# A change to a kernel

A Trainium2 kernel in raw Bass. Each change is traced through the code before it is run; then its result is given, and at the end why.

## The inputs

The reference program's inputs, by name, type and shape:

~~~text
L0_attn_x: float32 [2, 1024, 128]
L0_attn_miu_x: float32 [1, 1, 128]
L0_attn_lambda_: float32 [5, 1, 1, 128]
L0_attn_A_lora: float32 [128, 160]
L0_attn_B_lora: float32 [5, 32, 128]
L0_attn_td_miu: float32 [1, 1, 128]
L0_attn_td_A: float32 [128, 64]
L0_attn_td_B: float32 [64, 128]
L0_attn_u: float32 [2, 64]
L0_attn_Wr: float32 [128, 128]
L0_attn_Wk: float32 [128, 128]
L0_attn_Wv: float32 [128, 128]
L0_attn_Wg: float32 [128, 128]
L0_attn_Wo: float32 [128, 128]
L0_attn_gn_gamma: float32 [128]
L0_attn_gn_beta: float32 [128]
L0_ffn_router_w: float32 [128, 16]
L0_ffn_w1: float32 [16, 128, 256]
L0_ffn_b1: float32 [16, 256]
L0_ffn_w2: float32 [16, 256, 128]
L0_ffn_b2: float32 [16, 128]
L0_c: float32 [2, 128]
L0_wmod: float32 [128, 768]
L1_attn_Wq: float32 [128, 512]
L1_attn_Wk: float32 [128, 512]
L1_attn_Wv: float32 [128, 512]
L1_attn_Wo: float32 [512, 128]
L1_ffn_gate_w: float32 [8, 128]
L1_ffn_w1: float32 [8, 128, 704]
L1_ffn_w2: float32 [8, 704, 128]
L1_ffn_w3: float32 [8, 128, 704]
L1_c: float32 [2, 128]
L1_wmod: float32 [128, 768]
~~~

## The kernel

This version passes the check below. Parts that the changes do not touch are left out, as marked.

~~~python
from contextlib import ExitStack
import numpy as np
import concourse.bass as bass
from concourse import mybir
F32 = mybir.dt.float32
I32 = mybir.dt.int32
U32 = mybir.dt.uint32
ALU = mybir.AluOpType
ACT = mybir.ActivationFunctionType
AX = mybir.AxisListType
P = 128
BATCH, SEQ, C = 2, 1024, 128
CHUNKS = SEQ // P
TILES = BATCH * CHUNKS
LN_EPS = 1e-5
RW_HEADS, RW_DIM = 2, 64
LORA = 32
MIXES = 5
TD_RANK = 64
LEAF = 32
GN_EPS = 1e-5 * RW_HEADS
LEVELS = 7
E0, F0 = 16, 256
EXTRA0 = (BATCH * SEQ - 1) // P
OVER0 = E0 * P
# ... lines 26 to 31 stand in the diff
GROUPS = HL_HEADS * HL_DIM // P
HPG = P // HL_DIM
GAMMA = 0.99
E1, E1_LIVE, F1 = 8, 4, 704
FULL1 = F1 // P
# ... lines 37 to 42 left out
WIDE1 = (UNITS1 - E1_LIVE) // 2 - EARLY1
NARROW1 = UNITS1 + E1_LIVE - 1 - 2 * (WIDE1 + EARLY1)
TABLE1 = WIDE1 + NARROW1
TILES1 = EARLY1 + TABLE1
ALL1 = TILES1 + E1_LIVE
SLOTS1 = E1_LIVE * CAP1 + -(-NARROW1 // 2) * T1
PAY = C + 4
MAIN1 = FULL1 * P
EXPERT1 = 2 * F1 + (FULL1 + 1) * C
def shape_constants():
# ... lines 53 to 55 left out
    parts["ident"] = (row == col)
# ... lines 57 to 74 left out
    parts["pair"] = 2 * (row + SEQ * np.repeat(np.arange(BATCH), 2) - P) + np.tile(np.arange(2), BATCH)
# ... lines 76 to 82 left out
CONST_AT, _ = shape_constants()
CONST_COLS = max(b for _, b in CONST_AT.values())
def bass_adaln_stack(nc, t, out):
    ctx = ExitStack()
    with ctx:
        def sb(name, shape, dt=F32):
            return ctx.enter_context(nc.sbuf_tensor(name, shape, dt))
        def sem(name):
            return ctx.enter_context(nc.semaphore(name))
        const = sb("const", [P, CONST_COLS])
        def cst(name):
            a, b = CONST_AT[name]
            return const[:, a:b]
# ... lines 96 to 102 left out
        bank = [quad[:, i, :] for i in range(4)]
        bank.append(None)
        pair = ctx.enter_context(nc.psum_tensor("pair", [P, 1024], F32))
        bank[4] = ctx.enter_context(nc.psum_tensor("bank6", [P, 512], F32))
# ... lines 107 to 109 left out
        s_w1 = sem("s_w1")
# ... lines 111 to 114 left out
        t["moe1_w"] = nc.dram_tensor("moe1_w", (E1_LIVE, P, EXPERT1), F32, kind="Internal").ap()
        t["moe0_slots"] = nc.dram_tensor("moe0_slots", (SLOTS, PAY0), F32, kind="Internal").ap()
        s_w2 = sem("s_w2")
        mv0 = sb("mv0", [P, TILES, 2])
        rstd0 = sb("rstd0", [P, TILES])
        h_pay = sb("h_pay", [P, TILES, PAY0])
        h_all = h_pay[:, :, 0:C]
        router = sb("router", [P, E0])
        s_router = sem("s_router")
        gate = sb("g_gate", [P, E1_LIVE])
        gate_rows = sb("g_gate_rows", [P, E1_LIVE, C])
        s_gate = sem("s_gate1")
        yt = sb("e_yt", [P, TILES, C])
        weight = sb("router_weight", [P, TILES])
        slot0 = sb("slot_of_token", [P, TILES], U32)
        s_back = [sem(f"s_back{c}") for c in range(CHUNKS)]
        mx0 = sb("r_mx", [P, TILES, 8])
        oh0 = sb("r_oh", [P, TILES, E0])
# ... lines 133 to 149 stand in the diff
def rwkv_parameters(t):
    return {
        "lamb": ([P, MIXES], t["lambda_cols"]),
        "miu": ([P, 1], t["miu_col"]),
# ... lines 154 to 161 left out
        "td_b": ([TD_RANK, C], t["L0_attn_td_B"]),
        "wT": ([P, 5, C], t["rwkv_wT"].rearrange("w k n -> k w n")),
    }
USED0 = {"lora": ("miu", "a_lora"), "mix": ("lamb", "b_pad", "b_last"), "project": ("td_a", "wT", "td_b", "td_miu"),
# ... lines 166 to 172 stand in the diff
        def sem(name):
            return nc.alloc_semaphore(name)
        cT = sb("cT", [P, 2, BATCH])
        eT = sb("eT", [P, 2, BATCH])
# ... lines 177 to 180 left out
        stats = sb("stats", [P, TILES, 6])
        shift0 = sb("minus_mean_rstd", [P, TILES])
        s_c, s_ident, s_const = sem("s_c"), sem("s_ident"), sem("s_const")
        s_wmod = [sem("s_wmod0"), sem("s_wmod1")]
        s_x0, s_x, s_w0 = sem("s_x0"), sem("s_x"), {n: sem("s_w0_" + n) for n in USED0}
        s_exp, s_silu, s_cols, s_colv = sem("s_exp"), sem("s_silu"), sem("s_cols"), sem("s_colv")
# ... lines 187 to 266 left out
        s_gate = sem("s_gate")
# ... lines 268 to 270 left out
        h_bc = h_all.rearrange("p (b c) n -> p b c n", b=BATCH)
# ... lines 272 to 275 left out
        idx = sb("r_idx", [P, TILES, 8], U32)
        lg = sb("r_lg", [P, TILES, E0])
        WIDEST = (BATCHES[0][1] - BATCHES[0][0]) * BATCH + 1
# ... lines 279 to 281 left out
        places = sb("r_places", [P, TILES, E0])
        slotf = sb("r_slotf", [P, TILES])
        new_i = sb("r_new_i", [P, E0], I32)
        new = sb("r_new", [P, len(BATCHES), E0 + 1])
# ... lines 286 to 288 left out
        to_over = sb("r_to_over", [P, E0])
        mx_bc = mx[:, :, :].rearrange("p (b c) n -> p b c n", b=BATCH)
        slot_bc = slot[:, :].rearrange("p (b c) -> p b c", b=BATCH)
        s_rxt, s_rht, s_rlog, s_rmx, s_ridx = sem("s_rxt"), sem("s_rht"), sem("s_rlog"), sem("s_rmx"), sem("s_ridx")
# ... lines 293 to 298 stand in the diff
        def halves(a, m):
            return a[:, :].rearrange("p (k h e) -> p k h e", h=2, e=1 << m)
        def per(a, m):
            return a[:, :].rearrange("p (k h) -> p k h", h=2)
# ... lines 303 to 306 left out
        def _(sp):
# ... lines 308 to 310 left out
            sp.dma_start(const[:, 0:2 * P], t["const"][:, 0:2 * P]).then_inc(s_ident, 16)
# ... lines 312 to 314 left out
            for b in range(BATCH):
                sp.dma_start(x_bc[:, b, 1:, :], x_rows[:, b, 1:, :]).then_inc(s_x, 16)
            sp.dma_start(const[:, 2 * P:], t["const"][:, 2 * P:]).then_inc(s_const, 16)
            sp.wait_ge(s_w0["project"], 16 * 4)
            sp.wait_ge(s_x, 16 * BATCH)
            sp.wait_ge(s_const, 16)
            sp.dma_start(router[:, :], t["L0_ffn_router_w"]).then_inc(s_router, 16)
            sp.dma_start(gate[:, :], t["gate_cols"]).then_inc(s_gate1, 16)
            for n in "qkv":
                sp.dma_start(W1[n][:, :], t["L1_attn_W" + n]).then_inc(s_w1, 16)
            turned_wo = t["L1_attn_Wo"].rearrange("(j p) n -> p j n", p=P)
            sp.dma_start(W1["o"][HL_DIM:P, :, :], turned_wo[0:P - HL_DIM]).then_inc(s_w1, 16)
            sp.dma_start(W1["o"][0:HL_DIM, :, :], turned_wo[P - HL_DIM:P]).then_inc(s_w1, 16)
# ... lines 328 to 333 left out
            for e in range(E1_LIVE):
# ... lines 335 to 338 left out
            sp.dma_start(staged[TAIL1:P, :, 2 * F1 + MAIN1:],
                         blank[TAIL1:P, 0:1, 0:C].to_broadcast([P - TAIL1, E1_LIVE, C])).then_inc(s_w2, 16)
            sp.dma_start(t["moe0_slots"][0:USED_ROWS, :].rearrange("(q p) n -> p q n", p=P),
                         blank[:, 0:1, 0:C].to_broadcast([P, USED_ROWS // P, C])).then_inc(s_slab, 16)
            sp.dma_start(wall[:, :, :], t["experts0"].rearrange("e p n -> p e n")).then_inc(s_wall, 16)
# ... lines 344 to 349 stand in the diff
            eng.wait_ge(s_gT, i + 1)
        def steps(eng, front, step, tail):
            front()
            step(0, 0, True, False)
# ... lines 354 to 360 left out
        def _(dve):
# ... lines 362 to 366 left out
            dve.wait_ge(s_exp, 1)
            dve.tensor_scalar(eT[:, :, :], eT[:, :, :], 1.0, None, ALU.add).then_inc(s_silu, 1)
            dve.wait_ge(s_silu, 1)
            dve.reciprocal(eT[:, :, :], eT[:, :, :]).then_inc(s_silu, 1)
# ... lines 371 to 427 left out
            def gate(n):
                dve.scalar_tensor_tensor(out=gT[:, :], in0=eg[:, :], scalar=1.0, in1=bank[0][:, N:2 * N], op0=ALU.add,
                                         op1=ALU.mult).then_inc(s_gate, 1)
            def front():
# ... lines 432 to 437 left out
                dve.wait_ge(s_x, 16 * BATCH)
# ... lines 439 to 496 left out
            def chosen(k, tiles):
                for c in tiles:
# ... lines 499 to 502 left out
                    dve.max(mx_bc[:, c % BATCH, c // BATCH, :], source(k, c)).then_inc(s_rmx, 1)
                for c in tiles:
                    dve.wait_ge(s_rmx, c + 1)
                    dve.max_index(idx[:, c, :], mx_bc[:, c % BATCH, c // BATCH, :], source(k, c)).then_inc(s_ridx, 1)
            def one_hot(k):
# ... lines 508 to 511 left out
                dve.tensor_tensor(oh[:, at, :], cst("iota16")[:, None, :].to_broadcast([P, count, E0]),
                                  idf[:, at, None].to_broadcast([P, count, E0]), ALU.is_equal).then_inc(s_roh, 1)
            def place_of(k):
# ... lines 515 to 520 left out
                dve.scalar_tensor_tensor(out=new_i[:, :], in0=ranked[:, count, :], scalar=float(P), in1=full_k[:, :],
                                         op0=ALU.add, op1=ALU.subtract).then_inc(s_place, 1)
                dve.tensor_tensor(beyond[:, here, :], ranked, full_k[:, None, :].to_broadcast([P, count + 1, E0]),
                                  ALU.is_ge).then_inc(s_place, 1)
                dve.wait_ge(s_place, k * 10 + 1)
                dve.tensor_scalar(new_i[:, :], new_i[:, :], 7, None, ALU.logical_shift_right).then_inc(s_place, 1)
                dve.wait_ge(s_place, k * 10 + 3)
                dve.tensor_copy(new[:, k, 1:], new_i[:, :]).then_inc(s_place, 1)
                dve.wait_ge(s_place, k * 10 + 4)
                dve.tensor_tensor_scan(ends[:, k, :], cst("ones")[:, 0:E0 + 1], new[:, k, :], 0.0, ALU.mult,
                                       ALU.add).then_inc(s_place, 1)
                dve.wait_ge(s_place, k * 10 + 5)
                dve.scalar_tensor_tensor(out=delta[:, :], in0=ends[:, k, 0:E0], scalar=float(P), in1=over_k[:, :],
                                         op0=ALU.mult, op1=ALU.add).then_inc(s_place, 1)
                dve.wait_ge(s_place, k * 10 + 6)
                dve.tensor_tensor(shift[:, here, :], beyond[:, here, :],
                                  delta[:, None, :].to_broadcast([P, count + 1, E0]), ALU.mult).then_inc(s_place, 1)
                dve.wait_ge(s_place, k * 10 + 7)
                dve.tensor_tensor(target[:, here, :], shift[:, here, :], ranked, ALU.add).then_inc(s_place, 1)
                dve.wait_ge(s_place, k * 10 + 8)
                dve.tensor_tensor(places[:, at, :], target[:, 0:count, :], oh[:, at, :], ALU.mult).then_inc(s_place, 1)
                dve.wait_ge(s_place, k * 10 + 9)
                dve.tensor_reduce(slotf[:, at], places[:, at, :], AX.X, ALU.add).then_inc(s_place, 1)
            def next_of(k):
# ... lines 545 to 548 left out
                dve.tensor_copy(new[:, k + 1, 0:1], ends[:, k, E0:]).then_inc(s_next, 1)
# ... lines 550 to 552 left out
                dve.tensor_scalar(to_over[:, :], full_at[:, :], -1.0, float(OVER0), ALU.mult, ALU.add).then_inc(s_next, 1)
# ... lines 554 to 556 left out
            def step(i, q, prepare, tail):
# ... lines 558 to 563 left out
                for m in lv:
# ... lines 565 to 570 left out
                    dve.tensor_tensor(halves(rl[m + 1], m)[:, :, 1], halves(rl[m], m)[:, :, 1],
                                      tp[:, :, 0:1].to_broadcast([P, N >> (m + 1), 1 << m]), ALU.mult).then_inc(s_r, 1)
# ... lines 573 to 604 left out
                for k in range(4):
                    rows = slice(k * LEAF, (k + 1) * LEAF)
                    dve.tensor_copy(att[rows, :, rows], leafs[rows, :, :]).then_inc(s_att, 1)
# ... lines 608 to 626 left out
                place_of(2)
                next_of(2)
            def route_last(n, q):
                chosen(3, range(14, 16))
                one_hot(3)
# ... lines 632 to 637 stand in the diff
            def difference(n):
                pool.wait_ge(s_ht, n * 2 + 2)
                pool.wait_ge(s_carry, n + 1)
                pool.tensor_tensor(dxa[:, :, :], hT[:, :, 0:P], hT[:, :, 1:], ALU.subtract).then_inc(s_dxa, 1)
# ... lines 642 to 645 left out
            def deviations(c0, c1):
                pool.wait_ge(s_var, BATCH * c1)
                count = 2 * ((FIRST, NEXT, REST).index((c0, c1)))
# ... lines 649 to 652 left out
            def shifts(c0, c1):
                done = 2 * ((FIRST, NEXT, REST).index((c0, c1)) - 1)
# ... lines 655 to 676 left out
            def gated_heads(n, q):
                pool.wait_ge(s_z, n + 1)
                pool.wait_ge(s_gate, n + 1)
# ... lines 680 to 692 left out
            def slots_of(k):
                a, b = BATCHES[k]
                pool.wait_ge(s_place, k * 10 + 10)
                pool.tensor_copy(slot_bc[:, :, a:b].rearrange("p b c -> p c b"), place_cb[:, a:b, :]).then_inc(s_slot, 1)
                if k == 0:
                    pool.wait_ge(s_slab, 16)
                pool.wait_ge(s_slot, k + 1)
            def send(tiles):
                for n in tiles:
                    c = n % BATCH * CHUNKS + n // BATCH
                    pool.indirect_dma_start(out=t["moe0_slots"], out_offset=bass.IndirectOffsetOnAxis(
                        ap=slot[:, c:c + 1], axis=0), in_=h_all[:, c, :], in_offset=None).then_inc(s_sent, 16)
            def step(i, q, prepare, tail):
# ... lines 706 to 728 left out
                if i == CHUNKS - 2:
                    slots_of(0)
                    send(range(0, 2))
                if i == CHUNKS - 1:
                    send(range(2, 6))
                if tail:
                    moe_deviation(i - 1, 1 - q)
            def send_first(n, q):
                send(range(6, 8))
            def send_second(n, q):
                slots_of(1)
                send(range(8, 9))
            def send_third(n, q):
                send(range(9, 10))
            def send_last(n, q):
                send(range(10, 12))
                slots_of(2)
                send(range(12, 14))
                slots_of(3)
                send(range(14, 16))
            steps(pool, front, step, (send_first, deviation, send_second, gated_heads, send_third, add, moe_deviation,
                                      send_last))
            pool.wait_ge(s_iter, CHUNKS + 1)
        @block.scalar
        def _(act):
            sources = rwkv_parameters(t)
            def load(group):
# ... lines 756 to 760 left out
            act.activation(eT[:, :, :], cT[:, :, :], ACT.Exp, scale=-1.0).then_inc(s_exp, 1)
# ... lines 762 to 765 left out
            def modulate(n):
                act.wait_ge(s_xt, n + 1)
                act.wait_ge(s_carry, n + 1)
                for b in range(BATCH):
                    act.activation(hT[:, b, 1:], bank[1][:, b * P:(b + 1) * P], ACT.Identity,
                                   bias=mod_col[:, 0, 0, b:b + 1], scale=mod_col[:, 0, 1, b:b + 1]).then_inc(s_ht, 1)
            def norm(n):
                act.wait_ge(s_shift, 2 if n < NEXT[1] else 4)
                for b in range(BATCH):
                    c = n + b * CHUNKS
                    act.activation(xn[:, b, :], x_bc[:, b, n, :], ACT.Identity, bias=shift0[:, c:c + 1],
                                   scale=rstd[:, c:c + 1]).then_inc(s_xn, 1)
            def doubled(n, q, src, dst, plain):
                a, d = halves(src[q][0], 0), halves(dst, 0)
                act.activation(d[:, :, plain], a[:, :, plain], ACT.Copy).then_inc(s_diag, 1)
                act.activation(d[:, :, 1 - plain], a[:, :, 1 - plain], ACT.Copy, scale=bonus[:, 0:1]).then_inc(s_diag, 1)
            def lora_tanh(n):
                act.wait_ge(s_lora, n + 1)
                act.activation(lh[:, :], bank[1][:, 0:N], ACT.Tanh).then_inc(s_lh, 1)
                rows = slice(3 * LORA, 4 * LORA)
                act.activation(lh4[rows, :], bank[1][rows, N:2 * N], ACT.Tanh).then_inc(s_lh, 1)
# ... lines 787 to 789 left out
            def take_k_v(n, q):
                act.wait_ge(s_proj, n * 3 + 1)
                act.activation(kls[q][0][:, :], bank[2][:, 0:N], ACT.Copy).then_inc(s_evac, 1)
                act.activation(vs[q][:, :, :], bank[2][:, N:2 * N].rearrange("p (b n) -> p b n", b=BATCH),
                               ACT.Copy).then_inc(s_evac, 1)
            def take_decay_r_g(n, q):
# ... lines 796 to 798 left out
                act.activation(ew[:, :], bank[1][:, N:2 * N], ACT.Exp, bias=td_miu[:, 0:1]).then_inc(s_ew, 1)
                act.wait_ge(s_ew, n * 2 + 1)
                act.activation(tots[q][0][:, :], ew[:, :], ACT.Exp, scale=-1.0).then_inc(s_ew, 1)
                act.wait_ge(s_proj, n * 3 + 2)
                act.activation(rls[q][0][:, :], bank[3][:, 0:N], ACT.Copy).then_inc(s_evac, 1)
                act.wait_ge(s_proj, n * 3 + 3)
                act.activation(eg[:, :], bank[0][:, N:2 * N], ACT.Tanh, scale=0.5).then_inc(s_gT, 1)
# ... lines 806 to 813 left out
            def scale_heads(n, q):
                act.wait_ge(s_zt, n + 1)
                act.activation(zT[:, :, :], bank[4][:, N:2 * N].rearrange("p (b n) -> p b n", b=BATCH), ACT.Identity,
                               bias=beta[:, 0:1], scale=gamma[:, 0:1]).then_inc(s_z, 1)
            def take_logits(n):
                act.wait_ge(s_rlog, n + 1)
                act.activation(lg[:, n * BATCH:(n + 1) * BATCH, :],
                               bank[2][:, 256:256 + BATCH * E0].rearrange("p (b e) -> p b e", b=BATCH),
                               ACT.Copy).then_inc(s_rlg, 1)
            def take_h(n):
                act.wait_ge(s_rxt, n + 1)
                act.activation(hTr[:, :, :], bank[2][:, 0:N].rearrange("p (b n) -> p b n", b=BATCH),
                               ACT.Copy).then_inc(s_rht, 1)
            def step(i, q, prepare, tail):
                rl, kl = rls[q], kls[q]
                start(act, i)
                for m in lv:
# ... lines 831 to 834 left out
                    act.activation(halves(rl[m + 1], m)[:, :, 0], halves(rl[m], m)[:, :, 0],
                                   ACT.Copy).then_inc(s_rc, 1)
                    act.activation(halves(kl[m + 1], m)[:, :, 1], halves(kl[m], m)[:, :, 1],
                                   ACT.Copy).then_inc(s_rc, 1)
# ... lines 839 to 852 left out
                if prepare:
                    act.wait_ge(s_ktT, i + 1)
                    act.activation(ktm[:, :, :], bank[4][:, 0:N].rearrange("p (b n) -> p b n", b=BATCH),
                                   ACT.Copy).then_inc(s_ktm, 1)
                    decay_tanh(i + 1)
                    take_k_v(i + 1, 1 - q)
                scores = pair[:, :].rearrange("p (u n) -> p u n", u=4)
                act.wait_ge(s_leaf, i * 5 + 5)
                act.activation(att[0:64, :, 64:128], scores[0:64, :, 160:224], ACT.Copy).then_inc(s_off, 1)
                act.activation(att[0:32, :, 32:64], scores[0:32, :, 224:256], ACT.Copy).then_inc(s_off, 1)
                act.activation(att[64:96, :, 96:128], scores[64:96, :, 224:256], ACT.Copy).then_inc(s_off, 1)
                if prepare:
                    take_decay_r_g(i + 1, 1 - q)
                if i + 2 < CHUNKS:
                    norm(i + 2)
            def take_last_but_one(n, q):
                take_h(n - 1)
# ... lines 870 to 875 stand in the diff
                pe.wait_ge(s_wmod[layer], 16)
                for n in range(2):
                    at = layer * 4 + n * 2
                    last = pe.matmul(bank[3][:, at:at + 2], wmod[:, layer, n * C:(n + 1) * C], silu_c[:, layer, :],
                                     start=True, stop=True)
                last.then_inc(s_cols, 1)
            def rows(layer, parts, out):
                for k, part in enumerate(parts):
                    for b in range(BATCH):
                        at = (k * 2 + b) * C
                        last = pe.matmul(out[:, at:at + C], silu_c[:, layer, b:b + 1].to_broadcast([P, P]),
                                         wmod[:, layer, part * C:(part + 1) * C], start=True, stop=True)
                last.then_inc(s_rows, 1)
            def transpose_x(n):
                pe.wait_ge(s_xn, n * BATCH + BATCH)
                for b in range(BATCH):
                    last = pe.transpose(bank[1][:, b * P:(b + 1) * P], xn[:, b, :], cst("ident"))
# ... lines 893 to 898 left out
            def mix(n):
                pe.wait_ge(s_lh, n * 2 + 2)
                if not isinstance(n, int) or n:
                    pe.wait_ge(s_gate, n)
                for f in range(4):
                    rows = slice(f * LORA, (f + 1) * LORA)
                    pe.matmul(mixed(f), b_pad[rows, f, :], lh[rows, :], start=True, stop=True,
                              tile_position=(f * LORA, 0))
                rows = slice(3 * LORA, 4 * LORA)
# ... lines 908 to 947 left out
            def leaf_scores(slot, k_op, r_op):
                for u in range(4):
                    h, b = u // 2, u % 2
                    rows = slice(h * RW_DIM, (h + 1) * RW_DIM)
# ... lines 952 to 961 left out
            def keep_busy(count, of=4):
                for _ in range(count):
                    pe.matmul(bank[of][:, 0:N], cst("ident"), const[:, 0:N], start=True, stop=True)
# ... lines 965 to 984 left out
            def first_rows(k):
                out, first, count, wide = blocks(k)
                if k == 0:
                    pe.wait_ge(s_const, 16)
                    rows = cst("first16")
                else:
                    pe.wait_ge(s_place, k * 10 - 2)
                    rows = target[:, blocks(k - 1)[2], :]
# ... lines 993 to 1004 left out
            def step(i, q, prepare, tail):
# ... lines 1006 to 1036 left out
                if i == CHUNKS - 2:
                    pe.wait_ge(s_place, 8)
# ... lines 1039 to 1047 left out
                for b in range(BATCH):
                    for k in (0, 2):
                        s0 = b * P + k * LEAF
                        for h in range(RW_HEADS):
                            rows, at = slice(h * RW_DIM, (h + 1) * RW_DIM), (h * BATCH + b) * 256
# ... lines 1053 to 1055 left out
                for b in range(BATCH):
                    for h in range(RW_HEADS):
                        rows, at = slice(h * RW_DIM, (h + 1) * RW_DIM), (h * BATCH + b) * 256
# ... lines 1059 to 1098 left out
            def drain(n, q):
                transpose_h(n - 1)
                keep_busy(3, 3)
                first_rows(2)
                logits(n - 1)
                keep_busy(2, 3)
                ranks(2)
                transpose_heads(n, q)
                keep_busy(4, 3)
                output(n, q)
                keep_busy(3, 3)
                first_rows(3)
                keep_busy(5, 3)
                transpose_h(n)
# ... lines 1113 to 1125 stand in the diff
        def sem(name):
# ... lines 1127 to 1150 stand in the diff
        def down(k):
            return bank[k][:, 3 * P:4 * P]
        def weights(n):
            return wall[:, n, :] if n < E0 else wdyn[:, n - E0, :]
        @block.sync
        def _(sp):
            rows = t["moe0_slots"][0:USED_ROWS, :].rearrange("(e p) n -> p e n", p=P)
            def load_weights(d):
                e = sp.value_load(expert[0:1, d:d + 1], min_val=0, max_val=E0 - 1)
                sp.dma_start(wdyn[:, d, :], t["experts0"][bass.ds(e, 1), :, :].rearrange("e p n -> p (e n)"))\
                    .then_inc(s_wt[d], 16)
# ... lines 1162 to 1173 stand in the diff
                store(a, b)
        @block.gpsimd
        def _(pool):
            pool.wait_ge(s_out, 16 * len(STORES))
# ... lines 1178 to 1187 stand in the diff
                    act.activation(hid[n % DEPTH][:, f, :], bank[n % DEPTH][:, f * P:(f + 1) * P], ACT.Gelu,
# ... lines 1189 to 1208 stand in the diff
            def results(n):
                dve.wait_ge(e_down, n + 1)
                dve.tensor_copy(yg[:, n, :], down(n % DEPTH)).then_inc(e_y, 1)
            for n in range(-2, ALL + 3):
                if n + 2 < ALL:
                    inputs(n + 2)
                if n >= 3:
# ... lines 1216 to 1238 stand in the diff
                    pe.wait_ge(s_wall, 16)
                if n >= E0:
                    pe.wait_ge(s_wt[n - E0], 16)
                for f in range(2):
                    last = pe.matmul(bank[n % DEPTH][:, f * P:(f + 1) * P], weights(n)[:, f * P:(f + 1) * P],
                                     xgT[n % DEPTH][:, :], start=True, stop=True)
                last.then_inc(e_up, 1)
            def down_product(n):
                pe.wait_ge(e_gelu, 2 * n + 2)
                for f in range(2):
                    pe.matmul(down(n % DEPTH), hid[n % DEPTH][:, f, :], weights(n)[:, F0 + f * P:F0 + (f + 1) * P],
                              start=(f == 0), stop=False)
                pe.matmul(down(n % DEPTH), weights(n)[:, W0 - 1:W0].to_broadcast([P, P]), cst("ident"), start=False,
                          stop=True).then_inc(e_down, 1)
            for n in range(-2, ALL + 3):
                if n + 2 < ALL:
                    transpose(n + 2)
                if 0 <= n < ALL:
# ... lines 1257 to 1259 left out
            pe.wait_ge(e_y, ALL - 1)
            for _ in range(14):
                pe.matmul(bank[0][:, 0:2 * P], cst("ident"), const[:, 0:2 * P], start=True, stop=True)
def layer1_phase(nc, t, const, x_sb, x_bc, eps_pow, sbw, mod_col, mod_row, quad, bank, pair, cst, hT_all, W, s_w1, s_w2,
                 s_fill, gate_rows, yt, weight, slot0, s_back, wall, h_all, out):
    with ExitStack() as ctx:
        def sb(name, shape, dt=F32):
            return ctx.enter_context(nc.sbuf_tensor(name, shape, dt))
        def sem(name):
            return nc.alloc_semaphore(name)
# ... lines 1270 to 1292 left out
        s_gated, s_x = sem("h_s_gated"), sem("h_s_x")
        E = E1_LIVE
# ... lines 1295 to 1301 left out
        mx = sb("g_mx", [P, BATCH, 8])
# ... lines 1303 to 1321 left out
        ends = sb("g_ends", [1, E])
        step_of = sb("g_step_of", [1, E])
        le = sb("g_le", [1, TABLE1, E])
        ln = sb("g_ln", [1, TABLE1, E])
        te = sb("g_te", [1, TABLE1])
# ... lines 1327 to 1347 left out
        p_xn, p_turn, p_hT = sem("p_s_xn"), sem("p_s_turn"), sem("p_s_hT")
# ... lines 1349 to 1357 left out
        NT, NB = ALL1, 3
# ... lines 1359 to 1361 left out
        xg = [sb(f"f_xg{k}", [P, 2, PAY]) for k in range(NB)]
# ... lines 1363 to 1384 left out
        def live(i, k, d, last=UNITS):
# ... lines 1386 to 1413 left out
        def halves(n):
            return 1 if EARLY1 <= n < EARLY1 + 2 * NARROW1 and (n - EARLY1) % 2 else 2
        def before(n):
            return sum(halves(m) for m in range(n))
        def sent(q, n):
            return 16 * sum(halves(m) for m in range(n) if m % 2 == q)
        def entry(n):
            m = n - EARLY1
            return WIDE1 + m // 2 if halves(n) == 1 else m // 2 if m < 2 * NARROW1 else m - NARROW1
# ... lines 1423 to 1430 left out
        COUNT = (CHUNKS - 1, PER + 1)
        LATE = 3
        @block.tensor
        def _(pe):
# ... lines 1435 to 1446 stand in the diff
            pe.sem_inc(s_mask, 1)
# ... lines 1448 to 1453 stand in the diff
                b, j = q // GROUPS, q % GROUPS
                cols = slice(j * P, (j + 1) * P)
                hT = hT_all[:, b * CHUNKS + m, :]
                if j == 0:
                    pe.wait_ge(p_hT, m * BATCH + (b + 1))
                pe.wait_ge(s_qkv, (now + 3) * 2)
                if 0 <= i < CHUNKS - 1 and k in (5, 6):
                    pe.wait_ge(p_hT, (i + 1) * BATCH + k - 4)
                if enters(i, k):
                    enter(*enters(i, k))
# ... lines 1464 to 1467 left out
            def token_major(i, k):
# ... lines 1469 to 1474 left out
                if live(i, k, 1):
                    q = unit(i, k, 1)[1]
                    pe.wait_ge(s_qkv, (now + 3) * 2)
                    pe.transpose(token[:, 0:P], qk[q][:, 1, :], cst("ident"))
# ... lines 1479 to 1599 left out
            def turn(n):
# ... lines 1601 to 1605 left out
                for k in range(halves(n)):
                    rows = xg[n % NB][:, k, 0:C] if n < TILES1 else pays[(CHUNKS - 1) % 2][:, k, 0, 0:C]
# ... lines 1608 to 1655 left out
        def _(act):
            act.sem_inc(s_x, BATCH)
            def enter(c, b):
                act.wait_ge(p_turn, c * BATCH + b + 1)
                act.activation(hT_all[:, b * CHUNKS + c, :], entering(c, b), ACT.Identity, bias=mod_col[:, 1, 0, b:b + 1],
                               scale=mod_col[:, 1, 1, b:b + 1]).then_inc(p_hT, 1)
            for b in range(BATCH):
                enter(0, b)
            def step(i, k):
# ... lines 1665 to 1674 left out
                if live(i, k, 2):
# ... lines 1676 to 1679 left out
                    act.activation(vt[q][:, :], proj[:, 2 * P:3 * P], ACT.Copy,
                                   scale=cst("decay_inv")[:, 0:1]).then_inc(s_qkv, 1)
                    if enters(i, k):
                        enter(*enters(i, k))
                if live(i, k, 1):
                    q = unit(i, k, 1)[1]
                    act.wait_ge(s_tok, filled(i, k))
                    act.activation(kqt[q][:, :, :], token[:, 0:2 * P].rearrange("p (k n) -> p k n", k=2), ACT.Copy,
                                   scale=GAMMA ** P).then_inc(s_kqt, 1)
                    act.activation(kg[q][:, 0, :], token[:, 0:P], ACT.Copy,
                                   scale=cst("decay_inv")[:, 0:1]).then_inc(s_kqt, 1)
# ... lines 1691 to 1694 left out
                if k % GROUPS == 2 and live(i, k, -3):
# ... lines 1696 to 1699 left out
                    act.activation(added[b][:, :], token[:, 3 * P:4 * P], ACT.Copy,
                                   scale=cst("decay_out")[:, 0:1]).then_inc(s_outc, 1)
# ... lines 1702 to 1736 left out
        def _(dve):
# ... lines 1738 to 1935 left out
                dve.tensor_tensor_scan(pair_ends[:, :], cst("ones")[0:1, 0:E], npair[:, :], 0.0, ALU.mult,
                                       ALU.add).then_inc(s_tab, 1)
# ... lines 1938 to 1947 left out
                dve.tensor_tensor_scan(ends[:, :], cst("ones")[0:1, 0:E], rest[:, :], 0.0, ALU.mult,
                                       ALU.add).then_inc(s_tab, 1)
# ... lines 1950 to 2040 left out
        def _(pool):
# ... lines 2042 to 2076 left out
            def send(m, b, k):
                pay, slot = pays[m % 2], slots_of[m % 2]
                pool.indirect_dma_start(out=t["moe1_slots"], out_offset=bass.IndirectOffsetOnAxis(
                    ap=slot[:, b * 2 + k:b * 2 + k + 1], axis=0), in_=pay[:, b, k, :], in_offset=None)\
                    .then_inc(r_sent[m % 2], 16)
# ... lines 2082 to 2085 left out
                pool.tensor_scalar(pays[q][:, :, :, C], cst("pair").rearrange("p (b k) -> p b k", b=BATCH),
                                   float(2 * P * (q - 1)), None, ALU.add).then_inc(s_gset, 1)
# ... lines 2088 to 2171 left out
        def _(sp):
# ... lines 2173 to 2185 left out
            def load(n):
                s = halves(n)
                rows, at = (full_row, n) if n < EARLY1 else (row_of, entry(n))
# ... lines 2189 to 2213 left out
            rows = out.rearrange("b (c p) n -> b p c n", p=P)
# ... lines 2215 to 2269 left out
~~~

## The check

Each version is built for the chip and then run in the instruction-level simulator with its race detector on. The run must end, and the outputs must be finite and agree with the reference within bounds. A version can fail by a data race, a semaphore race, a deadlock, NaN or inf, wrong values, a read of memory that it has not written, or a refusal by the build. The simulator fills memory that was never written with NaN and refuses most reads of bytes that still belong to an earlier tile.

## Change 1, to the kernel above

~~~diff
--- before.py
+++ after.py
@@ -26,6 +26,7 @@
 USED_ROWS = OVER0 + EXTRA0 * P
 SLOTS = USED_ROWS
 BATCHES = ((0, 4), (4, 6), (6, 7), (7, 8))
+STATIC0 = ((0, 2), (2, 4), (4, 8), (8, 12), (12, 16))
 W0 = 2 * F0 + 3
 PAY0 = C
 HL_HEADS, HL_DIM = 16, 32
@@ -133,17 +134,18 @@
         idf0 = sb("r_idf", [P, TILES])
         ends0 = sb("r_ends", [P, len(BATCHES), E0 + 1])
         s_sent0, s_wall = sem("r_s_sent"), sem("s_wall")
+        expert0 = sb("expert_of_tile", [1, EXTRA0], I32)
+        s_static = [sem(f"e_s_static{g}") for g in range(len(STATIC0))]
         W0T = {n: sb(n, shape) for n, (shape, _) in rwkv_parameters(t).items()}
         halves = [pair[:, 0:512], pair[:, 512:1024]]
         wall = sb("wall", [P, E0, W0])
         with nc.cleanup_on_exit():
             rwkv_phase(nc, t, const, x_sb, x_bc, eps_pow, mod_col, mod_row, bank, pair, cst, W0T, mv0, rstd0, W1, s_w1,
                        s_w2, sbw, h_all, blank, s_fill, router, s_router, gate, s_gate,
-                       wall, s_wall, mx0, oh0, idf0, ends0, slot0, s_sent0)
+                       wall, s_wall, mx0, oh0, idf0, ends0, slot0, s_sent0, gate_rows, yt, weight, expert0, s_static)
         with nc.sbuf_tensor("hT_all", [P, TILES, P], F32) as hT_all:
             with nc.cleanup_on_exit():
-                expert_phase(nc, t, const, bank + halves, cst, wall, s_wall, h_all, ends0, s_sent0, mx0,
-                             gate, gate_rows, s_gate, yt, weight, slot0, s_back)
+                expert_phase(nc, t, const, bank + halves, cst, wall, s_wall, yt, slot0, s_back, expert0, s_static)
                 layer1_phase(nc, t, const, x_sb, x_bc, eps_pow, sbw[:, 1], mod_col, mod_row, quad, bank, pair, cst,
                              hT_all, W1, s_w1, s_w2, s_fill, gate_rows, yt, weight, slot0, s_back, wall, h_all,
                              out)
@@ -166,7 +168,7 @@
          "heads": ("bonus", "gamma", "beta")}
 def rwkv_phase(nc, t, const, x_sb, x_bc, eps_pow, mod_col, mod_row, bank, pair, cst, W0T, mv, rstd, W1, s_w1, s_w2,
                sbw_all, h_all, blank, s_fill, router, s_router, gate, s_gate1, wall, s_wall, mx, oh, idf, ends,
-               slot, s_sent):
+               slot, s_sent, gate_rows, yt, weight, expert, s_static):
     with ExitStack() as ctx:
         def sb(name, shape, dt=F32):
             return ctx.enter_context(nc.sbuf_tensor(name, shape, dt))
@@ -293,6 +295,10 @@
         s_roh, s_rank, s_place, s_rlg, s_slot = sem("s_roh"), sem("s_rank"), sem("s_place"), sem("s_rlg"), sem("s_slot")
         s_slab, s_next = sem("s_slab"), sem("s_next")
         s_nst, s_nrstd, s_nmod = sem("s_nst"), sem("s_nrstd"), sem("s_nmod")
+        le = sb("r_le", [1, EXTRA0, len(BATCHES), E0])
+        te = sb("r_te", [1, EXTRA0])
+        gelu_in = sb("r_gelu", [P, 1])
+        s_step, s_exps, s_grow = sem("r_s_step"), sem("r_s_exps"), sem("r_s_grow")
         block = ctx.enter_context(nc.Block())
         flat = "p b n -> p (b n)"
         lv = [mm for mm in range(LEVELS)]
@@ -344,6 +350,10 @@
             slots = t["moe1_slots"].rearrange("(q k p) n -> k p q n", k=2, p=P)
             for k in range(2):
                 sp.dma_start(slots[k], blank[:, k:k + 1, :].to_broadcast([P, SLOTS1 // T1, PAY])).then_inc(s_fill, 16)
+            sp.wait_ge(s_sent, 16 * TILES)
+            static = t["moe0_slots"][0:OVER0, :].rearrange("(e p) n -> p e n", p=P)
+            for g, (a, b) in enumerate(STATIC0):
+                sp.dma_start(yt[:, a:b, :], static[:, a:b, :]).then_inc(s_static[g], 16)
         def start(eng, i):
             if not isinstance(i, int) or i:
                 eng.wait_ge(s_state, i * 2)
@@ -632,6 +642,21 @@
                 place_of(3)
             steps(dve, front, step, (statistics, last_but_one, normalise, place_last_but_one, output, moe_input,
                                      route_last))
+            dve.wait_ge(s_place, len(BATCHES) * 10)
+            for k in range(len(BATCHES)):
+                dve.tensor_tensor(le[:, :, k, :], ends[0:1, k, None, 1:].to_broadcast([1, EXTRA0, E0]),
+                                  cst("iota15")[0:1, :, None].to_broadcast([1, EXTRA0, E0]), ALU.is_le).then_inc(s_step, 1)
+            dve.wait_ge(s_step, len(BATCHES))
+            dve.tensor_reduce(te[:, :], le[:, :, :, :].rearrange("p d k e -> p d (k e)"), AX.X, ALU.add)\
+                .then_inc(s_step, 1)
+            dve.wait_ge(s_step, len(BATCHES) + 1)
+            dve.tensor_copy(expert[:, :], te[:, :]).then_inc(s_step, 1)
+            dve.wait_ge(s_step, len(BATCHES) + 2)
+            dve.tensor_scalar(expert[:, :], expert[:, :], E0 - 1, None, ALU.bitwise_and).then_inc(s_step, 1)
+            dve.wait_ge(s_exps, 1)
+            dve.tensor_scalar(weight[:, :], weight[:, :], 1.0, None, ALU.add).then_inc(s_exps, 1)
+            dve.wait_ge(s_exps, 2)
+            dve.reciprocal(weight[:, :], weight[:, :]).then_inc(s_exps, 1)
         @block.gpsimd
         def _(pool):
             pool.sem_inc(s_iter, 1)
@@ -870,6 +895,11 @@
             def take_last(n, q):
                 take_h(n)
             steps(act, front, step, (take_last_but_one, scale_heads, take_last))
+            act.wait_ge(s_rmx, TILES)
+            act.activation(weight[:, :], mx[:, :, 0], ACT.Exp, scale=-1.0).then_inc(s_exps, 1)
+            act.wait_ge(s_grow, 1)
+            act.activation(gate_rows[:, :, :], pair[:, 0:E1_LIVE * C].rearrange("p (e n) -> p e n", e=E1_LIVE), ACT.Copy)
+            act.activation(gelu_in[:, :], cst("ones")[:, 0:1], ACT.Gelu)
         @block.tensor
         def _(pe):
             def columns(layer):
@@ -1113,13 +1143,22 @@
                 logits(n)
                 ranks(3)
             steps(pe, front, step, (drain,))
+            keep_busy(2, 3)
+            pe.wait_ge(s_gate1, 16)
+            for e in range(E1_LIVE):
+                last = pe.matmul(pair[:, e * C:(e + 1) * C], gate[:, e:e + 1].to_broadcast([P, P]), cst("ident"),
+                                 start=True, stop=True)
+            last.then_inc(s_grow, 1)
+            pe.wait_ge(s_slot, len(BATCHES))
+            keep_busy(4, 3)
+            pe.wait_ge(s_sent, 16 * (TILES - 1))
+            keep_busy(2, 3)
 def gather_results(pool, t, yt, slot, c, s_back):
     for b in range(BATCH):
         n = b * CHUNKS + c
         pool.indirect_dma_start(out=yt[:, n, :], out_offset=None, in_=t["moe0_slots"],
                                 in_offset=bass.IndirectOffsetOnAxis(ap=slot[:, n:n + 1], axis=0)).then_inc(s_back[c], 16)
-def expert_phase(nc, t, const, bank, cst, wall, s_wall, h_all, ends, s_sent, mx, gate,
-                 gate_rows, s_gate, yt, weight, slot, s_back):
+def expert_phase(nc, t, const, bank, cst, wall, s_wall, yt, slot, s_back, expert, s_static):
     with ExitStack() as ctx:
         def sb(name, shape, dt=F32):
             return ctx.enter_context(nc.sbuf_tensor(name, shape, dt))
@@ -1127,24 +1166,18 @@
             return nc.alloc_semaphore(name)
         ALL = E0 + EXTRA0
         DEPTH = len(bank)
-        LOADS = ((0, 2), (2, 4), (4, 8), (8, 12), (12, 16))
         OVER = ((0, 2), (2, 6), (6, 11), (11, EXTRA0))
         STORES = ((0, 4), (4, 8), (8, 12), (12, 16), (16, 20), (20, 24), (24, 28), (28, ALL))
-        le = sb("r_le", [1, EXTRA0, len(BATCHES), E0])
-        te = sb("r_te", [1, EXTRA0])
-        expert = sb("expert_of_tile", [1, EXTRA0], I32)
         wdyn = sb("e_w", [P, EXTRA0, W0])
-        xg = sb("e_xg", [P, ALL, C])
+        xg = sb("e_xg", [P, EXTRA0, C])
         xgT = [sb(f"e_xgT{k}", [P, P]) for k in range(DEPTH)]
         hid = [sb(f"e_hid{k}", [P, 2, P]) for k in range(DEPTH)]
         yg = sb("e_yg", [P, ALL, C])
-        s_step, s_tile, s_exp = sem("r_s_step"), sem("r_s_tile"), sem("r_s_exp")
-        s_x = [sem(f"e_s_x{g}") for g in range(len(LOADS) + len(OVER))]
+        s_x = [sem(f"e_s_x{g}") for g in range(len(OVER))]
         s_wt = [sem(f"e_s_wt{d}") for d in range(EXTRA0)]
         s_out = sem("e_s_out")
         e_xt, e_xc, e_up, e_gelu, e_down, e_y = (sem("e_s_xt"), sem("e_s_xc"), sem("e_s_up"), sem("e_s_gelu"),
                                                  sem("e_s_down"), sem("e_s_y"))
-        s_grow, s_growc = sem("e_s_grow"), sem("e_s_growc")
         block = ctx.enter_context(nc.Block())
         def tr(k):
             return bank[k][:, 2 * P:3 * P]
@@ -1162,12 +1195,8 @@
             def store(a, b):
                 sp.wait_ge(e_y, b)
                 sp.dma_start(rows[:, a:b, :], yg[:, a:b, :]).then_inc(s_out, 16)
-            sp.wait_ge(s_sent, 16 * TILES)
-            for g, (a, b) in enumerate(LOADS):
-                sp.dma_start(xg[:, a:b, :], rows[:, a:b, :]).then_inc(s_x[g], 16)
             for g, (a, b) in enumerate(OVER):
-                sp.dma_start(xg[:, E0 + a:E0 + b, :], rows[:, E0 + a:E0 + b, :]).then_inc(s_x[len(LOADS) + g], 16)
-            sp.wait_ge(s_tile, 1)
+                sp.dma_start(xg[:, a:b, :], rows[:, E0 + a:E0 + b, :]).then_inc(s_x[g], 16)
             for d in range(EXTRA0):
                 load_weights(d)
             for a, b in STORES:
@@ -1178,10 +1207,6 @@
             gather_results(pool, t, yt, slot, 0, s_back)
         @block.scalar
         def _(act):
-            act.wait_ge(s_grow, 1)
-            act.activation(gate_rows[:, :, :], bank[6][:, 0:E1_LIVE * C].rearrange("p (e n) -> p e n", e=E1_LIVE),
-                           ACT.Copy).then_inc(s_growc, 1)
-            act.activation(weight[:, :], mx[:, :, 0], ACT.Exp, scale=-1.0).then_inc(s_exp, 1)
             for n in range(ALL):
                 act.wait_ge(e_up, n + 1)
                 for f in range(2):
@@ -1189,20 +1214,6 @@
                                    bias=weights(n)[:, 2 * F0 + f:2 * F0 + f + 1]).then_inc(e_gelu, 1)
         @block.vector
         def _(dve):
-            for k in range(len(BATCHES)):
-                dve.tensor_tensor(le[:, :, k, :], ends[0:1, k, None, 1:].to_broadcast([1, EXTRA0, E0]),
-                                  cst("iota15")[0:1, :, None].to_broadcast([1, EXTRA0, E0]), ALU.is_le).then_inc(s_step, 1)
-            dve.wait_ge(s_step, len(BATCHES))
-            dve.tensor_reduce(te[:, :], le[:, :, :, :].rearrange("p d k e -> p d (k e)"), AX.X, ALU.add)\
-                .then_inc(s_step, 1)
-            dve.wait_ge(s_step, len(BATCHES) + 1)
-            dve.tensor_copy(expert[:, :], te[:, :]).then_inc(s_step, 1)
-            dve.wait_ge(s_step, len(BATCHES) + 2)
-            dve.tensor_scalar(expert[:, :], expert[:, :], E0 - 1, None, ALU.bitwise_and).then_inc(s_tile, 1)
-            dve.wait_ge(s_exp, 1)
-            dve.tensor_scalar(weight[:, :], weight[:, :], 1.0, None, ALU.add).then_inc(s_exp, 1)
-            dve.wait_ge(s_exp, 2)
-            dve.reciprocal(weight[:, :], weight[:, :]).then_inc(s_exp, 1)
             def inputs(n):
                 dve.wait_ge(e_xt, n + 1)
                 dve.tensor_copy(xgT[n % DEPTH][:, :], tr(n % DEPTH)).then_inc(e_xc, 1)
@@ -1216,23 +1227,15 @@
                     results(n - 3)
         @block.tensor
         def _(pe):
-            pe.wait_ge(s_gate, 16)
-            for e in range(E1_LIVE):
-                last = pe.matmul(bank[6][:, e * C:(e + 1) * C], gate[:, e:e + 1].to_broadcast([P, P]), cst("ident"),
-                                 start=True, stop=True)
-            last.then_inc(s_grow, 1)
-            for _ in range(3):
-                pe.matmul(bank[5][:, 0:2 * P], cst("ident"), const[:, 0:2 * P], start=True, stop=True)
             def transpose(n):
                 if n < E0:
-                    pe.wait_ge(s_x[[b > n for _, b in LOADS].index(True)], 16)
+                    pe.wait_ge(s_static[[b > n for _, b in STATIC0].index(True)], 16)
                 else:
-                    pe.wait_ge(s_x[len(LOADS) + [b > n - E0 for _, b in OVER].index(True)], 16)
+                    pe.wait_ge(s_x[[b > n - E0 for _, b in OVER].index(True)], 16)
                 if n >= DEPTH:
                     pe.wait_ge(e_y, n - DEPTH + 1)
-                if n == 6:
-                    pe.wait_ge(s_growc, 1)
-                pe.transpose(tr(n % DEPTH), xg[:, n, :], cst("ident")).then_inc(e_xt, 1)
+                rows = yt[:, n, :] if n < E0 else xg[:, n - E0, :]
+                pe.transpose(tr(n % DEPTH), rows, cst("ident")).then_inc(e_xt, 1)
             def up(n):
                 pe.wait_ge(e_xc, n + 1)
                 if n == 0:
@@ -1435,12 +1438,9 @@
             def enter(c, b):
                 pe.wait_ge(p_xn, c * BATCH + b + 1)
                 pe.transpose(entering(c, b), pxn[:, b, :], cst("ident")).then_inc(p_turn, 1)
-            for _ in range(5):
-                pe.matmul(bank[2][:, 0:2 * P], cst("ident"), const[:, 0:2 * P], start=True, stop=True)
-            for b in range(BATCH):
-                enter(0, b)
-            pe.wait_ge(p_hT, BATCH)
-            pe.wait_ge(s_w1, 16 * 5)
+            def keep_on(n):
+                for _ in range(n):
+                    pe.matmul(bank[2][:, 0:2 * P], cst("ident"), const[:, 0:2 * P], start=True, stop=True)
             pe.sem_inc(s_qkv, 2)
             pe.sem_inc(s_kqt, 2)
             pe.sem_inc(s_ng, 3)
@@ -1448,6 +1448,12 @@
             pe.sem_inc(s_gc, 1)
             pe.sem_inc(s_oc, 3)
             pe.sem_inc(s_ac, 1)
+            pe.wait_ge(s_w1, 16 * 5)
+            keep_on(8)
+            for b in range(BATCH):
+                enter(0, b)
+            keep_on(2)
+            pe.wait_ge(p_hT, BATCH)
             def project(i, k):
                 now = i * PER + k
                 m, q = unit(i, k, 2)
~~~

### Trace

1. The diff, hunk by hunk.
- `STATIC0` becomes a module constant: five ranges over tiles 0..15.
- The caller allocates `expert0` ([1, EXTRA0], I32) and five `s_static` semaphores outside both phases, and changes the argument lists.
- `rwkv_phase` takes `gate_rows, yt, weight, expert, s_static`. It gains SBUF `le`, `te`, `gelu_in` and semaphores `s_step`, `s_exps`, `s_grow`.
- The SP queue waits on `s_sent` and loads slot rows 0..OVER0-1 into `yt`.
- The vector tail computes `expert` and finishes `weight`.
- The scalar tail does the Exp of `mx`, the `gate_rows` copy from `pair`, and a Gelu on a constant.
- The tensor tail does warm-up matmuls in `bank[3]`, four gate matmuls in `pair[:, 0:512]`, and waits on `s_slot` and `s_sent`.
- `expert_phase` loses these parts, `LOADS`, `s_tile`, `s_growc` and others. `xg` shrinks to EXTRA0 tiles, and `transpose` reads `yt` for n < 16.
- The layer 1 tensor prologue is reordered around `keep_on`.

2. Constants: TILES = 2*8 = 16, EXTRA0 = 2047 // 128 = 15, ALL = 31, OVER0 = 16*128 = 2048. The view `static` is [128, 16, 128], matching `yt` [128, 16, 128]. `STATIC0` tiles 0..16 exactly. DRAM shapes agree.

3. Are the slot rows complete before `yt` is loaded? SP waits `sp.wait_ge(s_sent, 16 * TILES)`, which is 256. The sends are 0-1, 2-5, 6-7, 8, 9, 10-11, 12-13, 14-15, that is 16 DMAs at 16 each. Total 256, so that wait needs every one and nothing can substitute. The zero fill lies before them, through `pool.wait_ge(s_slab, 16)`. The overflow loads in the expert phase come from the same SP queue, after this wait, so dropping their own wait loses nothing.

4. Reader of `yt`: `pe.wait_ge(s_static[[b > n for _, b in STATIC0].index(True)], 16)`. n = 0 gives group 0, n = 2 group 1, n = 7 group 2, n = 15 group 4. Each semaphore has one DMA, so 16 means the whole transfer; the Trainium skill recommends one semaphore per in-flight slot. `s_static` is allocated outside `cleanup_on_exit`, as `s_wall` is, which also spans the two phases. For n = 16 the index is 0 in `OVER`, `xg[:, 0]`; n = 30 gives `xg[:, 14]`, the last.

5. Overwrite of `yt` by `gather_results`: pool waits `16 * len(STORES)`, and each store waits `e_y`, up to 31. The transposes from `yt` precede those results through `e_xc`, `e_up`, `e_gelu`, `e_down`. Ordered.

6. Vector tail. `wait_ge(s_place, 40)` matches ten increments for each of four batches. `le` [1, 15, 4, 16]: four writes raise `s_step` to 4; the reduce waits 4 and makes 5; the copy waits 5 and makes 6; the bitwise_and waits 6. Same-engine reads are each behind a semaphore. The wait at 40 is on `s_place`, and it covers `ends`, which is written by the scan, which increments `s_place`. `expert` is I32 for the and, in SBUF.

7. `load_weights` formerly stood behind `s_tile`; now `value_load(expert...)` has no wait. The ordering is the end of the first block and its cleanup, the same boundary that must carry `gate_rows`, whose activation has no increment. The body of the block exit is not printed; other first-phase results also cross it without a printed wait, for instance `ends0`, which the old expert phase read with no wait. No fault is shown.

8. `weight`: the scalar Exp waits `s_rmx` at 16, and `dve.max` increments it once for each of the 16 tiles, in vector order. `s_exps` goes 1 (scalar), 2, 3 (vector), each behind the previous one. No ambiguity.

9. Gate matmuls: `pe.wait_ge(s_gate1, 16)` has a single DMA behind it. They write `pair[:, 0:512]`, one bank. Earlier readers include the scalar copies from `scores`, which feed `att`, on which the last head outputs depend. Whether `blocks(3)` places its ranks in `pair`, where the vector engine might still be reading, lies in left-out lines 965 to 984. The scalar read waits `s_grow`. No fault can be shown there.

10. Now the last tensor waits. `pe.wait_ge(s_slot, len(BATCHES))` waits 4; `s_slot` is incremented by four pool copies, once per `slots_of(k)`, and this is the full total. Closed by the count.

11. Next, `pe.wait_ge(s_sent, 16 * (TILES - 1))`: the value is 240. Can different increments meet it? `s_sent` has sixteen DMAs, `.then_inc(s_sent, 16)` in `send`, for a total of 256. The threshold is fifteen DMAs' worth. If the last DMA is issued only after the first fifteen have landed, the set is unique. The printed issue order is `send(range(12, 14))`, `slots_of(3)`, `send(range(14, 16))`. `slots_of(3)` waits `s_place` at 40 and `s_slot` at 4, neither of which concerns DMA completion. Within `send(range(14, 16))` the loop issues tiles 14 and 15 back to back with no wait.

12. So DMAs 14 and 15, at least, are in flight together on one semaphore. Does the pool queue order their completion? The Trainium skill, in DMA: Bandwidth & Descriptors, says that nothing orders DMAs across the 16 engines, and that two DMAs sharing a semaphore can fill one another's count. Thus 240 may be reached by 0..14 complete, by 0..13 and 15 complete, or by mixed parts of each. This is a wait that different increments can meet.

13. Does harmlessness remove it? After the wait come only `keep_busy(2, 3)` matmuls on constants in `bank[3]`, so no data depends on it and values cannot go wrong. The check, however, names semaphore races as such. Among printed waits on DMA semaphores, the others are full totals (`s_x` 32, `s_w1` 80, `s_out` 128) or have one DMA per semaphore (`s_static[g]`, `s_wt[d]`), apart from the layer 1 helpers, whose users are left out. The 240 is the exception.

14. Remaining places. `gelu_in` [P, 1] takes `cst("ones")`, loaded through `s_const`; Gelu on a constant is legal. SBUF: the first phase grows by 3840 + 60 + 4 bytes plus padding, and the total cannot be formed from the printed lines; the second shrinks by 16*512 bytes.

15. Layer 1: the `sem_inc` credits move ahead of `enter`, and the waits on `p_hT` and `s_w1` remain. `keep_on(2)` now writes `bank[2][:, 0:256]` after the `enter` transposes, while the scalar engine reads `entering(c, b)`. Its bank is in a left-out line, so a collision cannot be shown. Removing `s_growc` is matched by removing the `if n == 6` wait.

16. Weighing. Data paths close: the `yt` loads need the full 256, and each load has its own semaphore. The one fault on printed lines is the partial wait of 240 on `s_sent`, met by interchangeable completions of unordered DMAs. It exists structurally on every schedule. The uncertain places (`pair` in step 9, `bank[2]` in step 15) rank below it. The forecast is a semaphore race, with some chance that the detector treats the pool queue's completions as ordered.

Verdict before the run: it fails with a semaphore race (chance of passing: 27 in 100).

### Result

The version failed with a semaphore race.

~~~text
SemaphoreRace: PE (I-3801) waits for semaphore $113 r_s_sent >= 240, which can be met by Pool (I-1537) (incremented it to 16), Pool (I-1540) (incremented it to 32), Pool (I-1585) (incremented it to 48), Pool (I-1588) (incremented it to 64), Pool (I-1591) (incremented it to 80), Pool (I-1594) (incremented it to 96), Pool (I-1602) (incremented it to 112), Pool (I-1605) (incremented it to 128), Pool (I-1616) (incremented it to 144), Pool (I-1622) (incremented it to 160), Pool (I-1632) (incremented it to 176), Pool (I-1635) (incremented it to 192), Pool (I-1641) (incremented it to 208), Pool (I-1644) (incremented it to 224), Pool (I-1650) (incremented it to 240) and also by Pool (I-1540) (incremented it to 32), Pool (I-1585) (incremented it to 48), Pool (I-1588) (incremented it to 64), Pool (I-1591) (incremented it to 80), Pool (I-1594) (incremented it to 96), Pool (I-1602) (incremented it t
~~~

## Trying a fix

Steps 11 and 12 already found this fault: PE's wait for r_s_sent >= 240 counts fifteen of sixteen unordered sends of 16 each, so the message can list alternative sets of Pool increments; its text is cut inside the second set. Only the full 256, `16 * TILES`, leaves one set.

~~~diff
--- before.py
+++ after.py
@@ -1152,5 +1152,5 @@
             pe.wait_ge(s_slot, len(BATCHES))
             keep_busy(4, 3)
-            pe.wait_ge(s_sent, 16 * (TILES - 1))
+            pe.wait_ge(s_sent, 16 * TILES)
             keep_busy(2, 3)
 def gather_results(pool, t, yt, slot, c, s_back):
~~~

The sixteen sends give exactly 256, so the wait needs every increment and no other set can meet it. It equals the SP queue's wait on the same semaphore. No send waits for the tensor tail on printed lines, so a deadlock is unlikely. The patch adds no memory. What remains is a second fault hidden by the first: reuse of `pair`, the shared `bank[2]`, or `gate_rows` crossing the block exit without an increment. Chance of passing: 77 in 100.

The patched version passed the check.

The run confirms that waiting for all sixteen sends removes the race and brings no deadlock. The patch cures the fault and keeps the rest of the change. It gives up the chance for the closing `keep_busy(2, 3)` to overlap the last landing send. The forecast's doubts about `pair` and `bank[2]` guess at left-out lines, and the run showed no fault there. The patched version was not run on a chip.

## Why change 1 failed

The rule, from the message, is that a wait must not be satisfiable by different increments. The DMA page of the Trainium skill agrees: DMAs across engines are unordered, and transfers sharing a semaphore fill each other's count. Before the change, the one printed wait on this semaphore was the full-total wait on the SP queue, and the tensor queue had none.

On a chip the early release would be harmless. After it PE runs only `keep_busy(2, 3)`, matmuls of constants into `bank[3]`, and the `yt` loads still wait for 256. Only the checker objects; no chip run is shown.

The trace in hindsight. Steps 11 and 12 decided it, with the right cause. Step 12 singled out DMAs 14 and 15 "at least"; the second set in the message leaves out the first increment, I-1537, so the ambiguity is not confined to the last two. Step 13 correctly found that no data depends on the wait. Step 14 miscounts, though nothing turns on it: the second phase also loses `le` and `te`, 3840 + 60 bytes, and `expert0`, 60 bytes, now lies outside both phases, so it takes space during the first phase too. Steps 9 and 15 rested on left-out lines, `blocks(3)` and the bank of `entering`, and step 7 on the block exit, whose body is not printed. The patched version keeps the lines in doubt and passed, which settles these doubts for the simulator only. Step 14 could not form the space total; the failing version was built and ran, so space held.

To carry over. When a change adds a wait on a semaphore shared by several DMAs, compare the threshold with the full total: a partial count is ambiguous unless each increment that it leaves out is ordered after the wait or after the increments that the wait counts, even if the wait only paces filler work.
